# A change to a kernel

A Trainium2 kernel in raw Bass. Each change is traced through the code before it is run; then its result is given, and at the end why.

## The inputs

From the reference program:

~~~python
kernel_name = 'mk_perceiver_d1_seqx_r4_5b818a'
~~~

The reference program's inputs, by name, type and shape:

~~~text
x: float32 [2, 256, 256]
ctx_1024: float32 [2, 4096, 256]
L0_xattn_w_q: float32 [256, 1024]
L0_xattn_w_k: float32 [256, 1024]
L0_xattn_w_v: float32 [256, 1024]
L0_xattn_w_o: float32 [1024, 256]
L0_attn_wq: float32 [256, 256]
L0_attn_wk: float32 [256, 256]
L0_attn_wv: float32 [256, 256]
L0_attn_wo: float32 [256, 256]
L0_ffn_Wg: float32 [256, 8]
L0_ffn_bg: float32 [8]
L0_ffn_W1: float32 [8, 256, 256]
L0_ffn_b1: float32 [8, 256]
L0_ffn_W2: float32 [8, 256, 256]
L0_ffn_b2: float32 [8, 256]
~~~

## The kernel

This version passes the check below. Parts that the changes do not touch are left out, as marked.

~~~python
from contextlib import ExitStack
import concourse.bass as bass
from concourse import mybir
FP32 = mybir.dt.float32
FP16 = mybir.dt.float16
BF16 = mybir.dt.bfloat16
ALU = mybir.AluOpType
ACT = mybir.ActivationFunctionType
AX = mybir.AxisListType
P = 128
B, TQ, TK, D = 2, 256, 4096, 256
T = B * TQ
NT = T // P
NC = D // P
XH, XD = 16, 64
HP = XH // 2
STEPS = HP * B
SLOTS = TK // P
KCH = TK // 512
CS = 512 // P
WS = 16.0
XSCALE = XD ** -0.5 / WS
MS = 256.0
# ... lines 24 to 29 stand in the diff
MX = 3
PK = 5
PV = 6
PM = 7
K_AT = {1: 0, 4: 1, 8: 2, 11: 3, 14: 4, 17: 5, 20: 6, 23: 7}
V_AT = {2: 1, 6: 2, 10: 3, 14: 4, 18: 5, 22: 6, 26: 7, 30: 0}
# ... lines 36 to 41 stand in the diff
NV = 4
def perceiver(nc, x, ctx, wq, wk, wv, wo, aq, ak, av, ao, gw, gb, w1, b1, w2, b2, out):
    stack = ExitStack()
    def sb(name, shape, dt=FP32):
        return stack.enter_context(nc.sbuf_tensor(name, shape, dt))
    def sem(name):
        return stack.enter_context(nc.semaphore(name))
    with stack:
        ps = stack.enter_context(nc.psum_tensor("ps", [P, 8, 512], FP32))
# ... lines 51 to 56 left out
        v_sb = sb("v_sb", [P, NV, CS, P])
# ... lines 58 to 74 left out
        ident = sb("ident", [P, P])
# ... lines 76 to 84 left out
        lo32 = ctx_lo[:, :, :, :].rearrange("p b c k -> p (b c k)").bitcast(FP32)
        w1_sb = hi32[:, 0:4096].rearrange("p (e c n) -> p e c n", e=E, c=NC)
        w2_sb = hi32[:, 4096:8192].rearrange("p (e c n) -> p e c n", e=E, c=NC)
        a_raw = lo32[:, 0:2048].rearrange("p (w t n) -> p w t n", w=4, t=NC)
        aqk_T = lo32[:, 2048:4096].rearrange("p (w c h d) -> p w c h d", w=2, c=NC, h=SH)
        avo_T = lo32[:, 4096:5120].rearrange("p (w c n) -> p w c n", w=2, c=NC)
        k1_32 = k1[:, :, :, :].rearrange("p b h k -> p (b h k)").bitcast(FP32)
# ... lines 92 to 125 stand in the diff
        s_wqk = [sem("s_wqk0"), sem("s_wqk1")]
        s_wv = [sem("s_wv0"), sem("s_wv1")]
        s_wo = [sem("s_wo0"), sem("s_wo1")]
        s_k2 = [sem("s_k2a"), sem("s_k2b")]
        s_ln = sem("s_ln")
# ... lines 131 to 142 left out
        s_v = sem("s_v")
# ... lines 144 to 147 left out
        s_sum = sem("s_sum")
# ... lines 149 to 155 left out
        s_red = sem("s_red")
# ... lines 157 to 162 left out
        s_ya = sem("s_ya")
        s_ps = sem("s_ps")
        s_aw = sem("s_aw")
        s_ew = sem("s_ew")
        s_small = sem("s_small")
        s_out = sem("s_out")
        s_tc = sem("s_tc")
        s_vec = sem("s_vec")
        s_vone = sem("s_vone")
        s_at = sem("s_at")
        s_ac = sem("s_ac")
        s_y = sem("s_y")
        s_x1 = sem("s_x1")
        s_qk = sem("s_qk")
# ... lines 177 to 192 stand in the diff
        s_ge = sem("s_ge")
        s_bt = sem("s_bt")
        s_bc = sem("s_bc")
# ... lines 196 to 198 left out
        s_dv = sem("s_dv")
# ... lines 200 to 212 left out
        def first_step(hp, b):
            return isinstance(hp, int) and hp == 0 and b == 0
# ... lines 215 to 227 stand in the diff
            sp.dma_start(w1_sb.rearrange("p e c n -> p (e c) n"),
                         w1.rearrange("e (c p) n -> p (e c) n", p=P)).then_inc(s_ew, 16)
# ... lines 230 to 260 stand in the diff
                    i = nc.gpsimd.memset(aqk_T[:, w, c, :, SD:32], 0.0)
# ... lines 262 to 273 stand in the diff
                    for t in range(NT):
# ... lines 275 to 300 stand in the diff
                if i >= 2:
                    pe.wait_ge(s_qx, i - 1)
                for c in range(NC):
                    mm = pe.matmul(ps[:, bank, :],
                                   aqk_T[:, w, c, 4 * g:4 * g + 4, :].rearrange("p h d -> p (h d)"),
                                   xnT[:, c, :], start=(c == 0), stop=(c == NC - 1))
                mm.then_inc(s_qk, 1)
            def lengths(i):
# ... lines 309 to 356 stand in the diff
            for t in range(NT):
                for c in range(NC):
                    mm = pe.matmul(ps[:, t, 0:D], xnT[:, c, t * P:(t + 1) * P], avo_T[:, 1, c, :],
                                   start=(c == 0), stop=(c == NC - 1))
                mm.then_inc(s_y, 1)
            pe.wait_ge(s_small, 64)
            pe.transpose(ps[:, 7, 0:E * NC], b1_raw[:, :], ident[0:E * NC, 0:E * NC]).then_inc(s_bt, 1)
            pe.wait_ge(s_ln, 3 * LN)
# ... lines 365 to 374 left out
            pe.wait_ge(s_x1, NT)
            pe.wait_ge(s_bc, 1)
            def hidden(i):
# ... lines 378 to 382 left out
                                   xnT[:, c, :], start=(c == 0), stop=(c == NC - 1))
                mm.then_inc(s_h, 1)
# ... lines 385 to 391 stand in the diff
                pe.wait_ge(s_hm, i + 1)
                for t in range(NT):
                    mm = pe.matmul(ps[:, t, 0:D], hid_m[:, i % 2, t * P:(t + 1) * P],
                                   w2_sb[:, e, it, :], start=False, stop=(i == E * NC - 1))
                mm.then_inc(s_y, 1)
            pe.wait_ge(s_g, 10)
# ... lines 398 to 404 stand in the diff
            for i in range(E * NC + 1):
                if i < E * NC:
                    hidden(i)
                if i >= 1:
                    outer(i - 1)
        def root_of_variance(act, part):
# ... lines 411 to 426 stand in the diff
                    nc.scalar.activation(xnT[:, c, :], ps[:, bank + c, :], ACT.Copy).then_inc(s_xc, 1)
            root_of_variance(act, 1)
            take_xnT(NC, 4)
            act.wait_ge(s_vp, NT)
            act.wait_ge(s_vone, 2)
            for t in range(NT):
# ... lines 433 to 439 stand in the diff
                    act.wait_ge(s_nm, i - 1)
                nc.scalar.activation(square[:, i % 2, :], ps[:, 4 + i % 2, :], ACT.Square) \
                    .then_inc(s_sq, 1)
            def rows(i):
                w, g = divmod(i, 4)
                act.wait_ge(s_nm, i + 1)
                if w == 0:
                    nc.scalar.activation(qx[:, g, :], ps[:, 4 + i % 2, :], ACT.Identity,
                                         bias=vecs[:, 1:2]).then_inc(s_qx, 1)
                else:
                    nc.scalar.activation(kx[:, g, :], ps[:, 4 + i % 2, :], ACT.Identity,
                                         bias=vecs[:, 0:1], scale=vecs[:, 4:5]).then_inc(s_qx, 1)
            for i in range(9):
                if i < 8:
# ... lines 454 to 476 stand in the diff
            nc.scalar.activation(b1_T[:, :], ps[:, 7, 0:E * NC], ACT.Copy).then_inc(s_bc, 1)
            take_xnT(3 * NC, 4)
            act.wait_ge(s_g, 2)
# ... lines 480 to 485 stand in the diff
                if i >= 2:
# ... lines 487 to 492 stand in the diff
                    dve.wait_ge(s_y, count(t))
# ... lines 494 to 551 stand in the diff
                return v.unsqueeze(2).to_broadcast([P, NT, E])
            dve.wait_ge(s_gl, 1)
            logits = ps[:, 6, 0:NT * E].rearrange("p (t e) -> p t e", e=E)
            nc.vector.tensor_reduce(gs[:, 0, :], logits, AX.X, ALU.max).then_inc(s_g, 1)
            dve.wait_ge(s_g, 1)
            nc.vector.tensor_tensor(lg[:, :, :], logits, per_token(gs[:, 0, :]), ALU.subtract) \
                .then_inc(s_g, 1)
            dve.wait_ge(s_ge, 1)
            nc.vector.tensor_reduce(gs[:, 1, :], ge[:, :, :], AX.X, ALU.add).then_inc(s_g, 1)
            dve.wait_ge(s_g, 3)
            nc.vector.reciprocal(gs[:, 1, :], gs[:, 1, :]).then_inc(s_g, 1)
            dve.wait_ge(s_g, 4)
            nc.vector.tensor_tensor(lg[:, :, :], ge[:, :, :], per_token(gs[:, 1, :]), ALU.mult) \
                .then_inc(s_g, 1)
            dve.wait_ge(s_g, 5)
            nc.vector.tensor_reduce(gs[:, 2, :], lg[:, :, :], AX.X, ALU.max).then_inc(s_g, 1)
            dve.wait_ge(s_g, 6)
# ... lines 569 to 575 stand in the diff
            nc.vector.tensor_reduce(gs[:, 3, :], best[:, :, :], AX.X, ALU.max).then_inc(s_g, 1)
            dve.wait_ge(s_g, 9)
            nc.vector.tensor_tensor(best[:, :, :], best[:, :, :], per_token(gs[:, 3, :]),
                                    ALU.is_equal).then_inc(s_g, 1)
            for i in range(E * NC):
# ... lines 581 to 583 left out
                if i >= 2:
                    dve.wait_ge(s_y, NT + i - 1)
                nc.vector.tensor_tensor(hid_m[:, i % 2, :], hid[:, i % 2, :], ps[:, 6 + e % 2, :],
                                        ALU.mult).then_inc(s_hm, 1)
# ... lines 588 to 590 left out
        def _(sp):
# ... lines 592 to 600 left out
            def load_wo(par, hp):
                sp.dma_start(wo_raw[:, par, :], wo[bass.ds(hp * P, P), :]).then_inc(s_wo[par], 16)
            def copy_k2(n, par):
                for half in range(2):
                    sp.wait_ge(s_kh, n * (2 * KCH) + KCH * (half + 1))
                    keys = slice(half * (TK // 2), (half + 1) * (TK // 2))
                    for h in range(2):
                        rows = slice(64 * h, 64 * h + 64)
                        sp.dma_start(k2[rows, par, h, keys], k1[rows, par, h, keys]) \
                            .then_inc(s_k2[half], 16)
            sp.dma_start(x_sb[:, :, :], x.rearrange("b (t p) c -> p (b t) c", p=P)).then_inc(s_x, 16)
            chunks = ctx.rearrange("b (n p t) c -> (b n) p t c", p=P, t=8)
            for n in range(8):
                if n >= 2:
                    sp.wait_ge(s_tp, 4 * (n - 1))
                sp.dma_start(stage[:, n % 2, :, :], chunks[n, :, :, :]).then_inc(s_ctx[n % 2], 16)
# ... lines 617 to 646 left out
        def _(pe):
# ... lines 648 to 749 left out
            def pv(g, s, n):
# ... lines 751 to 753 left out
                if s % CS == 0:
                    pe.wait_ge(s_vc, n * KCH + s // CS + 1)
# ... lines 756 to 760 left out
            def step(hp, b):
                n, more, first = step_of(hp, b), prepares(hp, b), first_step(hp, b)
                for s in range(SLOTS):
# ... lines 764 to 778 left out
                    elif s in V_AT and more:
                        project_v(0, n + 1, 1 - b)
                    if s == SUM_AT and not first:
# ... lines 782 to 787 stand in the diff
            pe.wait_ge(s_xc, NC)
            pe.wait_ge(s_tl, 16)
            project_q(0, 0)
            for j in range(KCH):
# ... lines 792 to 811 left out
            pe.wait_ge(s_ya, STEPS - 1)
# ... lines 813 to 816 left out
        def _(act):
            def split_k(n, par):
                act.wait_ge(s_wqk[par], load_count(n, par, 32))
                at_least(act, s_k, (n - 1) * KCH)
                nc.scalar.activation(wk_hi[:, par, :, :], wqk_raw[:, par, 1, :, :], ACT.Copy,
                                     scale=WS).then_inc(s_wkh, 1)
            def split_v(n, par):
                act.wait_ge(s_wv[par], load_count(n, par, 16))
                at_least(act, s_v, (n - 1) * KCH)
                nc.scalar.activation(wv_hi[:, par, :, :], wv_raw[:, par, :, :], ACT.Copy,
                                     scale=WS).then_inc(s_wvh, 1)
# ... lines 828 to 834 left out
            def take_k(j, n, par):
                act.wait_ge(s_k, n * KCH + j + 1)
                for h in range(2):
                    rows = slice(64 * h, 64 * h + 64)
                    nc.scalar.activation(k1[rows, par, h, 512 * j:512 * (j + 1)], ps[rows, PK, :],
                                         ACT.Copy).then_inc(s_kh, 1)
            def take_v(j, n):
                act.wait_ge(s_v, n * KCH + j + 1)
                nc.scalar.activation(v_sb[:, j % NV, :, :],
                                     ps[:, PV, :].rearrange("p (t n) -> p t n", t=CS),
                                     ACT.Copy).then_inc(s_vc, 1)
            def take_max(n, par):
                act.wait_ge(s_mt, n + 1)
                nc.scalar.activation(q2[64:P, par, 0, :], ps[64:P, PM, 0:TQ], ACT.Copy,
                                     scale=1.0 / MS)
                nc.scalar.activation(q2[0:64, par, 1, :], ps[0:64, PM, 0:TQ], ACT.Copy,
                                     scale=1.0 / MS).then_inc(s_mr, 1)
            def context(n):
                for g in range(4 * n, 4 * n + 4):
                    c, half = divmod(g % 4, 2)
# ... lines 855 to 858 left out
            def step(hp, b):
                n, more = step_of(hp, b), prepares(hp, b)
                for s in range(SLOTS):
# ... lines 862 to 866 left out
                    nc.scalar.activation(probs[:, s % NP, :, :],
                                         ps[:, SC + s % 2, :].rearrange("p (h q) -> p h q", h=2),
                                         ACT.Exp, scale=XSCALE).then_inc(s_exp, 1)
# ... lines 870 to 877 left out
                    elif s in V_AT and more:
                        take_v(0, n + 1)
                    if s == SPLIT_K_AT and not (isinstance(hp, int) and hp == HP - 1):
# ... lines 881 to 886 stand in the diff
                nc.scalar.activation(xnT[:, c, :], ps[:, MX + c, :], ACT.Copy).then_inc(s_xc, 1)
# ... lines 888 to 909 left out
        def _(dve):
            def layernorm(part):
                done = [LN * part]
                def link(i):
                    done[0] += 1
                    i.then_inc(s_ln, 1)
                    dve.wait_ge(s_ln, done[0])
# ... lines 917 to 923 left out
                dve.wait_ge(s_sd, part + 1)
# ... lines 925 to 984 left out
            def normalise(n):
                dve.wait_ge(s_sum, n + 1)
                nc.vector.reciprocal(o_rec[:, :], ps[:, PM, 0:TQ]).then_inc(s_rs, 1)
                dve.wait_ge(s_or, n + 1)
                dve.wait_ge(s_rs, n + 1)
                at_least(dve, s_yx, n)
                nc.vector.tensor_tensor(o_norm[:, :], o_raw[:, :], o_rec[:, :], ALU.mult) \
                    .then_inc(s_on, 1)
            def add_output(n, par):
# ... lines 994 to 996 left out
                nc.vector.tensor_tensor(rows, rows, ps[:, PM, :], ALU.add).then_inc(s_ya, 1)
            def step(hp, b):
                n, more, first = step_of(hp, b), prepares(hp, b), first_step(hp, b)
# ... lines 1000 to 1032 left out
            maxima(NU - 2, 0)
            maxima(NU - 1, 0)
            take_max(0)
# ... lines 1036 to 1041 stand in the diff
                step(hp, 0)
                step(hp, 1)
            step(HP - 1, 0)
            step(HP - 1, 1)
            take_output(STEPS - 1, STEPS * SLOTS - 1)
            normalise(STEPS - 1)
            add_output(STEPS - 1, 1)
            dve.wait_ge(s_ya, STEPS)
            tail_dve(dve, layernorm)
        @block.gpsimd
        def _(pool):
            nc.gpsimd.memset(ident[:, :], 0.0).then_inc(s_const, 1)
            nc.gpsimd.memset(sixteen[:, :], WS).then_inc(s_const, 1)
            pool.wait_ge(s_const, 2)
            nc.gpsimd.affine_select(out=ident[:, :], in_=ident[:, :], compare_op=ALU.not_equal,
                                    fill=1.0, base=0, pattern=[[-1, P]], channel_multiplier=1) \
                .then_inc(s_const, 1)
# ... lines 1059 to 1064 stand in the diff
                pairs = [probs[:, i:i + 2, :, :].rearrange("p k h q -> p (k h q)")
                         for i in range(0, NP, 2)]
                for s in range(3, SLOTS, 2):
                    pool.wait_ge(s_exp, slot_of(hp, b, s) + 1)
                    if s == 3:
                        at_least(pool, s_sum, n - 1)
                    else:
                        pool.wait_ge(s_ps, summed(n, s - 2))
                    nc.gpsimd.tensor_tensor(total, pairs[0] if s == 3 else total,
                                            pairs[s // 2 % (NP // 2)], ALU.add).then_inc(s_ps, 1)
            step(0, 0)
# ... lines 1076 to 1101 left out
~~~

## The check

Each version is built for the chip and then run in the instruction-level simulator with its race detector on. The run must end, and the outputs must be finite and agree with the reference within bounds. A version can fail by a data race, a semaphore race, a deadlock, NaN or inf, wrong values, a read of memory that it has not written, or a refusal by the build. The simulator fills memory that was never written with NaN and refuses most reads of bytes that still belong to an earlier tile.

## Change 1, to the kernel above

~~~diff
--- before.py
+++ after.py
@@ -24,6 +24,9 @@
 SH, SD = 16, 16
 E, F = 8, 256
 EPS = 1e-5
+IQ = 7
+DV = 7
+TC = 10
 LN = 9
 SC = 0
 ACC = 2
@@ -36,6 +39,8 @@
 MAX_AT = {3: 0, 5: 1, 6: 2, 7: 3, 10: 4, 11: 5, 13: 6, 15: 7, 16: 8, 18: 9, 19: 10, 21: 11, 22: 12,
           24: 13, 25: 14, 27: 15}
 Q_AT, SUM_AT, Y_AT, M_AT = 0, 5, 9, 30
+TURN_AT = {20: 0, 23: 1, 27: 2, 29: 3}
+TURN_BANK = (MX, MX + 1, PK, MX)
 SPLIT_K_AT, SPLIT_V_AT = 16, 12
 NU = 2 * KCH
 NP = 8
@@ -92,34 +97,42 @@
         k2_32 = k2[:, :, :, :].rearrange("p b h k -> p (b h k)").bitcast(FP32)
         qx = k1_32[:, 0:2048].rearrange("p (g t) -> p g t", g=4)
         kx = k1_32[:, 2048:4096].rearrange("p (g t) -> p g t", g=4)
-        dq = k1_32[:, 4096:6144].rearrange("p (g t) -> p g t", g=4)
-        dk = k1_32[:, 6144:8192].rearrange("p (g t) -> p g t", g=4)
-        ratio = k2_32[:, 0:2048].rearrange("p (n h q) -> p n h q", n=2, h=4)
-        root0 = k2_32[:, 2048:4096].rearrange("p (n h q) -> p n h q", n=2, h=4)
-        root2 = k2_32[:, 4096:6144].rearrange("p (n h q) -> p n h q", n=2, h=4)
-        square = k2_32[:, 6144:7168].rearrange("p (n t) -> p n t", n=2)
+        rq = k1_32[:, 4096:6144].rearrange("p (g t) -> p g t", g=4)
+        rk = k1_32[:, 6144:8192].rearrange("p (g t) -> p g t", g=4)
+        square = lo32[:, 5120:6144].rearrange("p (n t) -> p n t", n=2)
+        inv = lo32[:, 6144:6656]
+        inv_t = lo32[:, 6656:7168]
         p32 = probs[:, :, :, :].rearrange("p n h q -> p (n h q)")
-        weight = p32[:, 0:4096].rearrange("p (n k h q) -> p n k h q", n=2, k=2, h=4)
+        ratio = lo32[:, 0:4096].rearrange("p (n k h q) -> p n k h q", n=2, k=2, h=4)
+        root = p32[:, 0:4096].rearrange("p (n k h q) -> p n k h q", n=2, k=2, h=4)
+        weight = k2_32[:, 0:8192].rearrange("p (g k h q) -> p g k h q", g=4, k=2, h=4)
+        o_T = lo32[:, 5120:5632].rearrange("p (n q) -> p n q", n=2)
         hid = k2_32[:, 0:1024].rearrange("p (n t) -> p n t", n=2)
         hid_m = k2_32[:, 1024:2048].rearrange("p (n t) -> p n t", n=2)
         s32 = psums[:, :, :, :, :].rearrange("p b h k q -> p (b h k q)")
-        vx = s32[:, 0:NT * SH * (SD + 1)].rearrange("p (t h d) -> p t h d", t=NT, h=SH)
-        orec = s32[:, 1536:1600].rearrange("p (b t h) -> p b t h", b=B, t=2)
-        sel = sb("sel", [P, 3, P])
+        vx = s32[:, 0:2048].rearrange("p (t h d) -> p t h d", t=NT, h=SH)
+        orec = sb("orec", [P, B, 2, SH])
+        sel = sb("sel", [P, 2, P])
+        head_rows = sb("head_rows", [P, 4])
+        gather = sb("gather", [P, 240])
+        place = sb("place", [P, 4, P])
         vecs = sb("vecs", [P, 6])
-        sel_e = sb("sel_e", [E, E, P])
+        rvec = sb("rvec", [P, 10])
         ones1 = sb("ones1", [1, P])
         rank = sb("rank", [P, NT, E])
         gw_sb = sb("gw_sb", [P, NC, E])
         gb_sb = sb("gb_sb", [1, E])
-        b1_raw = sb("b1_raw", [E * NC, P])
         b1_T = sb("b1_T", [P, E * NC])
-        b2_sb = sb("b2_sb", [E, D])
         lg = sb("lg", [P, NT, E])
         ge = sb("ge", [P, NT, E])
         best = sb("best", [P, NT, E])
+        sel_b = sb("sel_b", [E, E, P], BF16)
         gs = sb("gs", [P, 4, NT])
-        best_T = sb("best_T", [E, T])
+        v32 = v_sb[:, :, :, :].rearrange("p n s d -> p (n s d)")
+        best_T = v32[0:E, 0:T]
+        best_b = v32[0:E, T:T + T // 2].bitcast(BF16)
+        b2_sb = v32[0:E, 768:768 + D]
+        b1_raw = v32[0:E * NC, 1024:1024 + P]
         s_const = sem("s_const")
         s_x = sem("s_x")
         s_ctx = [sem("s_ctx0"), sem("s_ctx1")]
@@ -177,16 +190,22 @@
         s_sq = sem("s_sq")
         s_nm = sem("s_nm")
         s_qx = sem("s_qx")
-        s_dx = sem("s_dx")
+        s_sl = sem("s_sl")
+        s_iq = sem("s_iq")
+        s_pl = sem("s_pl")
+        s_pq = sem("s_pq")
+        s_pk = sem("s_pk")
         s_vp = sem("s_vp")
         s_vx = sem("s_vx")
         s_dd = sem("s_dd")
         s_rt = sem("s_rt")
         s_r2 = sem("s_r2")
         s_ra = sem("s_ra")
-        s_iv = sem("s_iv")
+        s_lg = sem("s_lg")
         s_wt = sem("s_wt")
         s_o = sem("s_o")
+        s_oe = sem("s_oe")
+        s_ot = sem("s_ot")
         s_on2 = sem("s_on2")
         s_gl = sem("s_gl")
         s_g = sem("s_g")
@@ -215,13 +234,11 @@
         def prepares(hp, b):
             return not (isinstance(hp, int) and hp == HP - 1 and b == B - 1)
         def attn_units():
-            return [((b * 4 + g) * 2 + kt, b, g, kt) for b in range(B) for g in range(4)
-                    for kt in range(2)]
+            return [(((b * 4 + g) * 2 + kt) * 2 + jj, b * 4 + g, b, g, kt, jj) for b in range(B)
+                    for g in range(4) for kt in range(2) for jj in range(2)]
         def tail_sp(sp):
             sp.dma_start(gw_sb[:, :, :], gw.rearrange("(c p) e -> p c e", p=P)).then_inc(s_small, 16)
             sp.dma_start(gb_sb[:, :], gb.rearrange("(a e) -> a e", a=1)).then_inc(s_small, 16)
-            sp.dma_start(b1_raw[:, :], b1.rearrange("e (i p) -> (e i) p", p=P)).then_inc(s_small, 16)
-            sp.dma_start(b2_sb[:, :], b2).then_inc(s_small, 16)
             sp.wait_ge(s_v, (STEPS - 1) * KCH)
             for i, w in enumerate((aq, ak, av, ao)):
                 sp.dma_start(a_raw[:, i, :, :], w.rearrange("(t p) n -> p t n", p=P)).then_inc(s_aw, 16)
@@ -230,31 +247,44 @@
             sp.wait_ge(s_v, STEPS * KCH)
             sp.dma_start(w2_sb.rearrange("p e c n -> p (e c) n"),
                          w2.rearrange("e (c p) n -> p (e c) n", p=P)).then_inc(s_ew, 16)
+            sp.wait_ge(s_sum, STEPS)
+            sp.dma_start(b1_raw[:, :], b1.rearrange("e (i p) -> (e i) p", p=P)).then_inc(s_small, 16)
+            sp.dma_start(b2_sb[:, :], b2).then_inc(s_small, 16)
             sp.wait_ge(s_x1, 2 * NT)
             sp.dma_start(out.rearrange("b (t p) c -> p (b t) c", p=P), x_sb[:, :, :]).then_inc(s_out, 16)
             sp.wait_ge(s_out, 16)
-        def tail_pool(pool):
-            nc.gpsimd.memset(sel[:, :, :], 0.0).then_inc(s_tc, 1)
-            nc.gpsimd.memset(sel_e[:, :, :], 0.0).then_inc(s_tc, 1)
+        def tail_constants(pool):
+            for i, tile in enumerate((sel[:, :, :], sel_b[:, :, :], gather[:, :], place[:, :, :])):
+                nc.gpsimd.memset(tile, 0.0).then_inc(s_tc, 1)
+                pool.wait_ge(s_tc, i + 1)
             nc.gpsimd.memset(ones1[:, :], 1.0).then_inc(s_tc, 1)
-            pool.wait_ge(s_tc, 3)
-            for i, r in enumerate((16, 17, 0)):
-                nc.gpsimd.memset(sel[:, i, r:P:32], 1.0).then_inc(s_tc, 1)
-                pool.wait_ge(s_tc, 4 + 3 * i)
-                nc.gpsimd.affine_select(out=sel[:, i, r:P:32], in_=sel[:, i, r:P:32],
-                                        compare_op=ALU.is_ge, fill=0.0, base=0, pattern=[[-32, 4]],
-                                        channel_multiplier=1).then_inc(s_tc, 1)
-                pool.wait_ge(s_tc, 5 + 3 * i)
-                nc.gpsimd.affine_select(out=sel[:, i, r:P:32], in_=sel[:, i, r:P:32],
-                                        compare_op=ALU.is_ge, fill=0.0, base=15, pattern=[[32, 4]],
-                                        channel_multiplier=-1).then_inc(s_tc, 1)
-                pool.wait_ge(s_tc, 6 + 3 * i)
-            nc.gpsimd.affine_select(out=sel_e[:, :, :], in_=sel_e[:, :, :], compare_op=ALU.not_equal,
+            done = 5
+            nc.gpsimd.memset(head_rows[:, :], 1.0).then_inc(s_tc, 1)
+            for base, step, mult in ((0, -32, 1), (15, 32, -1)):
+                done += 1
+                pool.wait_ge(s_tc, done)
+                nc.gpsimd.affine_select(out=head_rows[:, :], in_=head_rows[:, :],
+                                        compare_op=ALU.is_ge, fill=0.0, base=base,
+                                        pattern=[[step, 4]], channel_multiplier=mult) \
+                    .then_inc(s_tc, 1)
+            pool.wait_ge(s_tc, done + 1)
+            for i, r in enumerate((16, 17)):
+                nc.gpsimd.tensor_copy(sel[:, i, r:P:32], head_rows[:, :])
+            nc.gpsimd.tensor_copy(gather[:, 112:128].rearrange("p (j r) -> p j r", r=4),
+                                  head_rows[:, :].unsqueeze(2).to_broadcast([P, 4, 4]))
+            for g in range(4):
+                nc.gpsimd.tensor_tensor(
+                    place[:, g, :].rearrange("p (j r) -> p j r", r=32)[:, :, 0:4],
+                    ident[:, 16 * g:16 * g + 16].rearrange("p (j r) -> p j r", r=4),
+                    ident[:, 64 + 16 * g:80 + 16 * g].rearrange("p (j r) -> p j r", r=4), ALU.add)
+            nc.gpsimd.affine_select(out=sel_b[:, :, :], in_=sel_b[:, :, :], compare_op=ALU.not_equal,
                                     fill=1.0, base=0, pattern=[[-1, E], [0, P]],
                                     channel_multiplier=1).then_inc(s_tc, 1)
+            pool.wait_ge(s_tc, done + 2)
             for e in range(E):
                 i = nc.gpsimd.memset(rank[:, :, e], float(E - e))
             i.then_inc(s_tc, 1)
+        def tail_pool(pool):
             pool.wait_ge(s_v, (STEPS - 1) * KCH)
             for w in range(2):
                 for c in range(NC):
@@ -262,12 +292,43 @@
             i.then_inc(s_vone, 1)
             pool.wait_ge(s_sum, STEPS)
             for t in range(NT):
-                i = nc.gpsimd.memset(vx[:, t, :, SD:SD + 1], 1.0)
+                nc.gpsimd.memset(vx[:, t, :, SD:SD + 1], 1.0)
+                i = nc.gpsimd.memset(vx[:, t, :, SD + 1:32], 0.0)
             i.then_inc(s_vone, 1)
-            for i in range(len(attn_units())):
-                pool.wait_ge(s_r2, i + 1)
-                nc.gpsimd.tensor_tensor(root2[:, i % 2, :, :], root0[:, i % 2, :, :],
-                                        root2[:, i % 2, :, :], ALU.add).then_inc(s_ra, 1)
+            for gg in range(8):
+                pool.wait_ge(s_r2, gg + 1)
+                if gg >= 4:
+                    pool.wait_ge(s_o, gg - 3)
+                nc.gpsimd.tensor_tensor(
+                    weight[:, gg % 4, :, :, :].rearrange("p k h q -> p (k h q)"),
+                    root[:, gg % 2, :, :, :].rearrange("p k h q -> p (k h q)"),
+                    ratio[:, gg % 2, :, :, :].rearrange("p k h q -> p (k h q)"),
+                    ALU.add).then_inc(s_ra, 1)
+        def turn_weights(pe, w):
+            if w == 0:
+                pe.wait_ge(s_aw, 4 * 16)
+                pe.wait_ge(s_red, STEPS * NU)
+            if w == 3:
+                pe.wait_ge(s_ac, 1)
+            for c in range(NC):
+                for t in range(NC):
+                    mm = pe.transpose(ps[:, TURN_BANK[w], (NC * c + t) * P:(NC * c + t + 1) * P],
+                                      a_raw[:, w, t, c * P:(c + 1) * P], ident[:, :])
+            mm.then_inc(s_at, 1)
+        def take_turned(act, w):
+            act.wait_ge(s_at, w + 1)
+            if w < 2:
+                if w == 0:
+                    act.wait_ge(s_vone, 1)
+                nc.scalar.activation(
+                    aqk_T[:, w, :, :, 0:SD].rearrange("p c h d -> p (c h) d"),
+                    ps[:, TURN_BANK[w], :].rearrange("p (h d) -> p h d", d=SD),
+                    ACT.Copy).then_inc(s_ac, 1)
+            else:
+                if w == 2:
+                    act.wait_ge(s_v, STEPS * KCH)
+                nc.scalar.activation(avo_T[:, w - 2, :, :].rearrange("p c n -> p (c n)"),
+                                     ps[:, TURN_BANK[w], :], ACT.Copy).then_inc(s_ac, 1)
         def tail_pe(pe):
             def transposes(src, bank):
                 for c in range(NC):
@@ -275,26 +336,17 @@
                         mm = pe.transpose(ps[:, bank + c, t * P:(t + 1) * P],
                                           src[:, t, c * P:(c + 1) * P], ident[:, :])
                     mm.then_inc(s_xt, 1)
-            pe.wait_ge(s_aw, 4 * 16)
+            pe.wait_ge(s_ln, 2 * LN)
+            pe.wait_ge(s_ac, 4)
             pe.wait_ge(s_or, STEPS)
-            for w in range(4):
-                for c in range(NC):
-                    for t in range(NC):
-                        mm = pe.transpose(ps[:, w, (NC * c + t) * P:(NC * c + t + 1) * P],
-                                          a_raw[:, w, t, c * P:(c + 1) * P], ident[:, :])
-                mm.then_inc(s_at, 1)
-            pe.wait_ge(s_ln, 2 * LN)
-            pe.wait_ge(s_ya, STEPS)
             transposes(xn, 4)
             pe.wait_ge(s_xc, 2 * NC)
-            pe.wait_ge(s_ac, 4)
             for t in range(NT):
                 for c in range(NC):
                     mm = pe.matmul(ps[:, t, 0:D], xnT[:, c, t * P:(t + 1) * P], avo_T[:, 0, c, :],
                                    start=(c == 0), stop=(c == NC - 1))
                 mm.then_inc(s_vp, 1)
-            pe.wait_ge(s_tc, 14)
-            pe.wait_ge(s_vone, 1)
+            pe.wait_ge(s_tc, TC)
             def qk(i):
                 w, g = divmod(i, 4)
                 bank = 4 + i % 2
@@ -309,48 +361,69 @@
                 w, g = divmod(i, 4)
                 pe.wait_ge(s_sq, i + 1)
                 pe.matmul(ps[:, 4 + i % 2, :], sel[:, w, :], square[:, i % 2, :],
-                          start=False, stop=True, skip_group_check=True)
-                if i >= 2:
-                    pe.wait_ge(s_dx, i - 1)
-                pe.matmul(ps[:, 6 + i % 2, :], sel[:, 2, :], square[:, i % 2, :],
-                          start=True, stop=True).then_inc(s_nm, 1)
+                          start=False, stop=True, skip_group_check=True).then_inc(s_nm, 1)
+                mm = pe.matmul(ps[:, 6, :], gather[:, 112 - 16 * i:240 - 16 * i], square[:, i % 2, :],
+                               start=(i == 0), stop=(i == 7))
+                mm.then_inc(s_sl, 1)
             for i in range(9):
                 if i < 8:
                     qk(i)
                 if i >= 1:
                     lengths(i - 1)
+            pe.wait_ge(s_iq, IQ)
+            pe.wait_ge(s_qx, 8)
+            for g in range(4):
+                for w in range(2):
+                    if g >= 1:
+                        pe.wait_ge((s_pq, s_pk)[w], g)
+                    rows = slice(64 * w, 64 * w + 64)
+                    pe.matmul(ps[:, 4 + w, :], place[rows, g, :], inv[rows, :],
+                              start=True, stop=True).then_inc(s_pl, 1)
             pe.wait_ge(s_vx, NT)
-            def distances(i, b, g, kt):
-                if i == 0:
-                    pe.wait_ge(s_qx, 8)
-                    pe.wait_ge(s_dx, 8)
-                else:
-                    pe.wait_ge(s_rt, 3 * i)
+            def distances(m, b, g, kt, jj):
+                if m == 0:
+                    pe.wait_ge(s_pq, 4)
+                    pe.wait_ge(s_pk, 4)
+                if m >= 2:
+                    pe.wait_ge(s_rt, 2 * (m - 1))
                 keys = slice((2 * b + kt) * P, (2 * b + kt + 1) * P)
-                for half, left, right in ((0, kx, qx), (1, dk, dq)):
-                    for j in range(4):
+                for half, left, right in ((0, kx, qx), (1, rk, rq)):
+                    for j in (2 * jj, 2 * jj + 1):
                         mm = pe.matmul(ps[:, j, half * TQ:(half + 1) * TQ],
                                        left[32 * j:32 * j + 32, g, keys],
                                        right[32 * j:32 * j + 32, g, b * TQ:(b + 1) * TQ],
                                        start=True, stop=True)
                 mm.then_inc(s_dd, 1)
-            def average(i, b, g):
-                pe.wait_ge(s_wt, i + 1)
-                for j in range(4):
-                    for t in range(2):
-                        for kt in range(2):
-                            col = (4 * g + j) * (SD + 1)
-                            mm = pe.matmul(ps[:, 4 + 2 * b + t, col:col + SD + 1],
-                                           weight[:, g % 2, kt, j, t * P:(t + 1) * P],
-                                           vx[:, 2 * b + kt, 4 * g + j, :],
-                                           start=(kt == 0), stop=(kt == 1))
+            def average(gg, b, g):
+                pe.wait_ge(s_wt, gg + 1)
+                if gg >= 2:
+                    pe.wait_ge(s_oe, gg - 1)
+                for kt in range(2):
+                    for j in range(4):
+                        mm = pe.matmul(ps[32 * j:32 * j + 32, 4 + gg % 2, 0:TQ],
+                                       vx[:, 2 * b + kt, 4 * g + j, :], weight[:, g, kt, j, :],
+                                       start=(kt == 0), stop=(kt == 1))
                 mm.then_inc(s_o, 1)
-            units = attn_units()
-            for n, (i, b, g, kt) in enumerate(units):
-                distances(i, b, g, kt)
-                if i >= 2 and kt == 0:
-                    average(i - 1, *units[n - 1][1:3])
-            average(15, B - 1, 3)
+            def turn_average(gg, b, g):
+                pe.wait_ge(s_oe, gg + 1)
+                if gg == 4:
+                    pe.wait_ge(s_on2, 1)
+                for t in range(2):
+                    mm = pe.transpose(ps[:, 6 + t, g * P:(g + 1) * P], o_T[:, gg % 2, t * P:(t + 1) * P],
+                                      ident[:, :])
+                mm.then_inc(s_ot, 1)
+            for m, gg, b, g, kt, jj in attn_units():
+                distances(m, b, g, kt, jj)
+                if b == 1 and kt == 1 and jj == 1:
+                    average(g, 0, g)
+                    if g >= 1:
+                        turn_average(g - 1, 0, g - 1)
+            turn_average(3, 0, 3)
+            for g in range(4):
+                average(4 + g, 1, g)
+                if g >= 1:
+                    turn_average(3 + g, 1, g - 1)
+            turn_average(7, 1, 3)
             pe.wait_ge(s_on2, B)
             transposes(xn, 0)
             pe.wait_ge(s_xc, 3 * NC)
@@ -385,7 +458,7 @@
                 if it == 0:
                     if e >= 2:
                         pe.wait_ge(s_hm, NC * (e - 1))
-                    pe.matmul(ps[:, 6 + e % 2, :], sel_e[:, e, :], best_T[:, :],
+                    pe.matmul(ps[:, 6 + e % 2, :], sel_b[:, e, :], best_b[:, :],
                               start=True, stop=True).then_inc(s_bt, 1)
             def outer(i):
                 e, it = divmod(i, NC)
@@ -398,7 +471,7 @@
             for t in range(NT):
                 mm = pe.transpose(ps[0:E, 7, t * P:(t + 1) * P], best[:, t, :], ident[:, :])
             mm.then_inc(s_bt, 1)
-            pe.wait_ge(s_bc, 2)
+            pe.wait_ge(s_bc, 3)
             for t in range(NT):
                 pe.matmul(ps[:, t, 0:D], best_T[:, t * P:(t + 1) * P], b2_sb[:, :],
                           start=True, stop=False)
@@ -411,16 +484,6 @@
             act.wait_ge(s_ln, LN * part + 3)
             nc.scalar.activation(rstd[:, :], var[:, :], ACT.Sqrt).then_inc(s_sd, 1)
         def tail_act(act):
-            act.wait_ge(s_at, 2)
-            act.wait_ge(s_vone, 1)
-            for w in range(2):
-                nc.scalar.activation(
-                    aqk_T[:, w, :, :, 0:SD].rearrange("p c h d -> p (c h) d"),
-                    ps[:, w, :].rearrange("p (h d) -> p h d", d=SD), ACT.Copy).then_inc(s_ac, 1)
-            act.wait_ge(s_at, 4)
-            for w in range(2):
-                nc.scalar.activation(avo_T[:, w, :, :].rearrange("p c n -> p (c n)"), ps[:, 2 + w, :],
-                                     ACT.Copy).then_inc(s_ac, 1)
             def take_xnT(base, bank):
                 act.wait_ge(s_xt, base + NC)
                 for c in range(NC):
@@ -433,7 +496,6 @@
                 nc.scalar.activation(vx[:, t, :, 0:SD],
                                      ps[:, t, 0:D].rearrange("p (h d) -> p h d", d=SD),
                                      ACT.Copy).then_inc(s_vx, 1)
-            act.wait_ge(s_vec, 1)
             def squares(i):
                 act.wait_ge(s_qk, i + 1)
                 if i >= 2:
@@ -454,23 +516,31 @@
                     squares(i)
                 if i >= 1:
                     rows(i - 1)
-            def roots(i):
-                act.wait_ge(s_rt, 3 * i + 3)
-                if i >= 2:
-                    act.wait_ge(s_wt, i - 1)
-                nc.scalar.activation(root0[:, i % 2, :, :], ratio[:, i % 2, :, :], ACT.Sqrt, scale=2.0)
-                nc.scalar.activation(root2[:, i % 2, :, :], ratio[:, i % 2, :, :], ACT.Sqrt, scale=2.0,
-                                     bias=vecs[:, 5:6]).then_inc(s_r2, 1)
-            def weights(i, g, kt):
-                act.wait_ge(s_iv, i + 1)
-                if i >= 4 and kt == 0:
-                    act.wait_ge(s_o, i // 2 - 1)
-                nc.scalar.activation(weight[:, g % 2, kt, :, :], root0[:, i % 2, :, :], ACT.Square) \
-                    .then_inc(s_wt, 1)
-            units = attn_units()
-            for n, (i, b, g, kt) in enumerate(units):
-                roots(i)
-                weights(i, g, kt)
+            for g in range(4):
+                act.wait_ge(s_pl, 2 * g + 1)
+                nc.scalar.activation(rq[:, g, :], ps[:, 4, :], ACT.Copy).then_inc(s_pq, 1)
+            def flat(v):
+                return v.rearrange("p k h q -> p (k h q)")
+            def roots(gg):
+                act.wait_ge(s_rt, 8 * (gg + 1))
+                if gg >= 2:
+                    act.wait_ge(s_ra, gg - 1)
+                nc.scalar.activation(flat(root[:, gg % 2, :, :, :]), flat(ratio[:, gg % 2, :, :, :]),
+                                     ACT.Sqrt, scale=2.0)
+                nc.scalar.activation(flat(ratio[:, gg % 2, :, :, :]), flat(ratio[:, gg % 2, :, :, :]),
+                                     ACT.Sqrt, scale=2.0, bias=vecs[:, 5:6]).then_inc(s_r2, 1)
+            def weights(gg, g):
+                act.wait_ge(s_ra, gg + 1)
+                nc.scalar.activation(flat(weight[:, g, :, :, :]), flat(weight[:, g, :, :, :]),
+                                     ACT.Ln).then_inc(s_lg, 1)
+                act.wait_ge(s_lg, gg + 1)
+                nc.scalar.activation(flat(weight[:, g, :, :, :]), flat(weight[:, g, :, :, :]),
+                                     ACT.Exp, scale=-2.0).then_inc(s_wt, 1)
+            for b in range(B):
+                for g in range(4):
+                    roots(4 * b + g)
+                for g in range(4):
+                    weights(4 * b + g, g)
             take_xnT(2 * NC, 0)
             root_of_variance(act, 2)
             act.wait_ge(s_bt, 1)
@@ -480,6 +550,7 @@
             nc.scalar.activation(ge[:, :, :], lg[:, :, :], ACT.Exp).then_inc(s_ge, 1)
             act.wait_ge(s_bt, 2)
             nc.scalar.activation(best_T[:, :], ps[0:E, 7, :], ACT.Copy).then_inc(s_bc, 1)
+            nc.scalar.activation(best_b[:, :], ps[0:E, 7, :], ACT.Copy).then_inc(s_bc, 1)
             act.wait_ge(s_bc, 1)
             for i in range(E * NC):
                 act.wait_ge(s_h, i + 1)
@@ -487,6 +558,37 @@
                     act.wait_ge(s_hm, i - 1)
                 nc.scalar.activation(hid[:, i % 2, :], ps[:, 4 + i % 2, :], ACT.Gelu,
                                      bias=b1_T[:, i:i + 1]).then_inc(s_hg, 1)
+        def row_vectors(dve):
+            done = [0]
+            def link(i):
+                done[0] += 1
+                i.then_inc(s_dv, 1)
+                dve.wait_ge(s_dv, done[0])
+            def ones_at(out, columns):
+                return nc.vector.tensor_reduce(out, columns, AX.XY if len(columns.shape) > 2 else AX.X,
+                                               ALU.add)
+            for i, r in enumerate((16, 17)):
+                ones_at(vecs[:, i:i + 1], ident[:, r:P:32])
+            ones_at(vecs[:, 3:4], ident[:, :].rearrange("p (j d) -> p j d", d=32)[:, :, 0:SD])
+            nc.vector.memset(vecs[:, 5:6], 2.0)
+            for r in range(4):
+                ones_at(rvec[:, r:r + 1], ident[:, r:P:4])
+            ones_at(rvec[:, 4:5], ident[:, 0:64])
+            link(ones_at(rvec[:, 5:6], ident[:, 64:P]))
+            nc.vector.tensor_scalar(vecs[:, 4:5], vecs[:, 3:4], -3.0, 1.0, ALU.mult, ALU.add)
+            r0, r1, r2, r3, rq_, rk_ = (rvec[:, i:i + 1] for i in range(6))
+            sign, value, first, temp = (rvec[:, i:i + 1] for i in range(6, 10))
+            nc.vector.tensor_tensor(first, r0, r1, ALU.add)
+            link(nc.vector.tensor_tensor(temp, r2, r3, ALU.add))
+            nc.vector.tensor_scalar(value, rk_, 1e6, rq_, ALU.mult, ALU.add).then_inc(s_vec, 1)
+            dve.wait_ge(s_vec, 1)
+            link(nc.vector.tensor_tensor(value, value, temp, ALU.mult))
+            link(nc.vector.tensor_tensor(temp, r2, r3, ALU.subtract))
+            link(nc.vector.tensor_tensor(sign, rk_, rq_, ALU.subtract))
+            link(nc.vector.tensor_tensor(temp, temp, sign, ALU.mult))
+            link(nc.vector.tensor_tensor(sign, r0, r1, ALU.subtract))
+            nc.vector.tensor_tensor(sign, sign, temp, ALU.add).then_inc(s_vec, 1)
+            assert done[0] == DV
         def tail_dve(dve, layernorm):
             def residual(part, count):
                 for t in range(NT):
@@ -494,58 +596,60 @@
                     nc.vector.tensor_tensor(x_sb[:, t, :], x_sb[:, t, :], ps[:, t, 0:D], ALU.add) \
                         .then_inc(s_x1, 1)
                 dve.wait_ge(s_x1, NT * (part + 1))
-            dve.wait_ge(s_const, 5)
-            for i, r in enumerate((16, 17, 0)):
-                nc.vector.tensor_reduce(vecs[:, i:i + 1], ident[:, r:P:32], AX.X, ALU.add)
-            nc.vector.tensor_reduce(vecs[:, 3:4], ident[:, :].rearrange("p (j d) -> p j d", d=32)
-                                    [:, :, 0:SD], AX.XY, ALU.add).then_inc(s_dv, 1)
-            nc.vector.memset(vecs[:, 5:6], 2.0)
-            dve.wait_ge(s_dv, 1)
-            nc.vector.tensor_scalar(vecs[:, 4:5], vecs[:, 3:4], -3.0, 1.0, ALU.mult, ALU.add) \
-                .then_inc(s_vec, 1)
             layernorm(1)
-            for i in range(8):
-                w, g = divmod(i, 4)
-                dve.wait_ge(s_nm, i + 1)
-                if i == 0:
-                    dve.wait_ge(s_vec, 1)
-                nc.vector.tensor_scalar((dq, dk)[w][:, g, :], ps[:, 6 + i % 2, :], -1.0,
-                                        vecs[:, 2:3], ALU.mult, ALU.add).then_inc(s_dx, 1)
-            def ratios(i):
-                dve.wait_ge(s_dd, i + 1)
-                if i >= 2:
-                    dve.wait_ge(s_r2, i - 1)
-                nc.vector.tensor_scalar(ratio[:, i % 2, :, :], ps[:, 0:4, TQ:2 * TQ], 1e-6, None,
-                                        ALU.max).then_inc(s_rt, 1)
-                dve.wait_ge(s_rt, 3 * i + 1)
-                nc.vector.reciprocal(ratio[:, i % 2, :, :], ratio[:, i % 2, :, :]).then_inc(s_rt, 1)
-                dve.wait_ge(s_rt, 3 * i + 2)
-                nc.vector.scalar_tensor_tensor(ratio[:, i % 2, :, :], ps[:, 0:4, 0:TQ], 0.0,
-                                               ratio[:, i % 2, :, :], ALU.max, ALU.mult) \
+            done = [0]
+            def link(i):
+                done[0] += 1
+                i.then_inc(s_iq, 1)
+                dve.wait_ge(s_iq, done[0])
+            dve.wait_ge(s_sl, 8)
+            link(nc.vector.tensor_scalar(inv, ps[:, 6, :], -1.0, 1.0, ALU.mult, ALU.add))
+            link(nc.vector.tensor_scalar(inv_t, inv, 0.0, 1e-18, ALU.is_equal, ALU.mult))
+            link(nc.vector.tensor_tensor(inv, inv, inv_t, ALU.add))
+            link(nc.vector.reciprocal(inv, inv))
+            link(nc.vector.tensor_scalar(inv, inv, rvec[:, 6:7], 0.0, ALU.mult, ALU.max))
+            link(nc.vector.tensor_scalar(inv_t, inv, 0.0, rvec[:, 7:8], ALU.is_gt, ALU.mult))
+            link(nc.vector.scalar_tensor_tensor(inv, inv, rvec[:, 8:9], inv_t, ALU.mult, ALU.add))
+            for g in range(4):
+                dve.wait_ge(s_pl, 2 * g + 2)
+                nc.vector.tensor_copy(rk[:, g, :], ps[:, 5, :]).then_inc(s_pk, 1)
+            def ratios(m, gg, kt, jj):
+                dve.wait_ge(s_dd, m + 1)
+                if kt == 0 and jj == 0 and gg >= 2:
+                    dve.wait_ge(s_ra, gg - 1)
+                heads = slice(2 * jj, 2 * jj + 2)
+                part = ratio[:, gg % 2, kt, heads, :]
+                nc.vector.tensor_scalar(part, ps[:, heads, 0:TQ], 0.0, None, ALU.max) \
                     .then_inc(s_rt, 1)
-            def inverses(i):
-                dve.wait_ge(s_ra, i + 1)
-                nc.vector.reciprocal(root0[:, i % 2, :, :], root2[:, i % 2, :, :]).then_inc(s_iv, 1)
-            def normalise(b, base):
-                dve.wait_ge(s_o, 4 * (b + 1))
-                o = ps[:, 4 + 2 * b:6 + 2 * b, 0:SH * (SD + 1)].rearrange("p t (h d) -> p t h d", h=SH)
+                dve.wait_ge(s_rt, 2 * m + 1)
+                nc.vector.scalar_tensor_tensor(part, ps[:, heads, TQ:2 * TQ], 1e6, part,
+                                               ALU.min, ALU.mult).then_inc(s_rt, 1)
+            def take_average(gg):
+                dve.wait_ge(s_o, gg + 1)
+                if gg >= 2:
+                    dve.wait_ge(s_ot, gg - 1)
+                nc.vector.tensor_copy(o_T[:, gg % 2, :], ps[:, 4 + gg % 2, 0:TQ]).then_inc(s_oe, 1)
+            def normalise(b):
+                dve.wait_ge(s_ot, 4 * (b + 1))
+                o = ps[:, 6:8, :].rearrange("p t (h d) -> p t h d", h=SH)
                 for t in range(2):
                     i = nc.vector.reciprocal(orec[:, b, t, :], o[:, t, :, SD])
                 i.then_inc(s_dv, 1)
-                dve.wait_ge(s_dv, base + 1)
+                dve.wait_ge(s_dv, DV + b + 1)
                 for t in range(2):
                     i = nc.vector.tensor_tensor(
                         xn[:, 2 * b + t, :].rearrange("p (h d) -> p h d", h=SH), o[:, t, :, 0:SD],
                         orec[:, b, t, :].unsqueeze(2).to_broadcast([P, SH, SD]), ALU.mult)
                 i.then_inc(s_on2, 1)
-            ratios(0)
-            for i in range(16):
-                if i + 1 < 16:
-                    ratios(i + 1)
-                inverses(i)
-                if i == 9:
-                    normalise(0, 1)
-            normalise(1, 2)
+            for m, gg, b, g, kt, jj in attn_units():
+                ratios(m, gg, kt, jj)
+                if b == 1 and kt == 0 and jj == 0 and g >= 1:
+                    take_average(g - 1)
+            take_average(3)
+            normalise(0)
+            for gg in range(4, 8):
+                take_average(gg)
+            normalise(1)
             residual(0, lambda t: t + 1)
             layernorm(2)
             def per_token(v):
@@ -569,7 +673,7 @@
             nc.vector.tensor_tensor(best[:, :, :], lg[:, :, :], per_token(gs[:, 2, :]), ALU.is_equal) \
                 .then_inc(s_g, 1)
             dve.wait_ge(s_g, 7)
-            dve.wait_ge(s_tc, 14)
+            dve.wait_ge(s_tc, TC)
             nc.vector.tensor_tensor(best[:, :, :], best[:, :, :], rank[:, :, :], ALU.mult) \
                 .then_inc(s_g, 1)
             dve.wait_ge(s_g, 8)
@@ -782,6 +886,8 @@
                         sums(n - 1, 1 - b, n + 1 if more else None)
                     if s == Y_AT and not first:
                         project_o(n - 1, 1 - b)
+                    if s in TURN_AT and not more:
+                        turn_weights(pe, TURN_AT[s])
             transposes_x()
             for n in range(4):
                 transposes_ctx(n)
@@ -881,6 +987,8 @@
                         split_k(n + 2, b)
                     if s == SPLIT_V_AT and more:
                         split_v(n + 1, 1 - b)
+                    if s in TURN_AT and not more:
+                        take_turned(act, TURN_AT[s])
             root_of_variance(act, 0)
             act.wait_ge(s_xt, NC)
             for c in range(NC):
@@ -1036,6 +1144,8 @@
             split_k(1, 1)
             for n in range(4, 8):
                 context(n)
+            dve.wait_ge(s_const, 5)
+            row_vectors(dve)
             step(0, 0)
             step(0, 1)
             with dve.Fori(1, HP - 1) as hp:
@@ -1059,6 +1169,8 @@
             for h in range(2):
                 pool.wait_ge(s_const, 3 + h)
                 nc.gpsimd.memset(k2[64 - 64 * h:P - 64 * h, :, h, :], MS).then_inc(s_const, 1)
+            pool.wait_ge(s_const, 5)
+            tail_constants(pool)
             def step(hp, b):
                 n = step_of(hp, b)
                 total = psums[:, b, :, :, :].rearrange("p k h q -> p (k h q)")
~~~

### Trace

1. The diff, in order.
 - Constants: `IQ`, `DV`, `TC`, `TURN_AT`, `TURN_BANK`.
 - Views: `ratio`, `square`, `inv`, `inv_t`, `o_T` in `lo32`; `root` in `p32`; `weight` in `k2_32`; `best_T`, `best_b`, `b2_sb`, `b1_raw` in `v_sb`; `vx` widened. New tiles: `orec`, `head_rows`, `gather`, `place`, `rvec`, `sel_b`.
 - Semaphores: `s_dx` and `s_iv` go; `s_sl`, `s_iq`, `s_pl`, `s_pq`, `s_pk`, `s_lg`, `s_oe`, `s_ot` come.
 - SP: `b1_raw` and `b2_sb` load after `s_sum` reaches STEPS.
 - Pool: `tail_constants` moves to the front; `tail_pool` adds the roots into `weight`.
 - `turn_weights` and `take_turned` move into the last `step`, banks 3, 4, 5, 3.
 - PE tail: gather, place, distances, averages, turned averages, bf16 gate selector.
 - ACT tail: roots, Ln and Exp. DVE: `row_vectors`, inverse chain, `ratios`, `take_average`, `normalise`.

2. Do the views fit? `vx` is 4*16*32 = 2048 words; `psums` holds B times the pool's flattened `total`, 2*(2*2*256) = 2048. `ratio` and `root` each take 2*2*4*256 = 4096 words. In `lo32`, `square` is 5120:6144, `inv` 6144:6656, `inv_t` 6656:7168, all past `avo_T`, which ends at 5120. In `v32`, 0:512, 512:768, 768:1024 and 1024:1152 are disjoint inside 4*4*128 = 2048. New tiles cost 256+16+960+2048+40+2048 = 5368 bytes per partition; 8192 are released (`sel` 512, `sel_e` 4096, `b1_raw` 512, `b2_sb` 1024, `best_T` 2048). Space shrinks.

3. Does `TC = 10` match? Four memsets give 1 to 4, `ones1` 5, `head_rows` 6, its two selects 7 and 8, `sel_b` 9, `rank` 10. `done` is 7 after the loop, so the waits are for 8 and 9. The writes into `sel`, `gather` and `place` follow the wait for 8 and precede the increment to 10. The count agrees.

4. Does `DV = 7` match? The links in `row_vectors` are: the last `ones_at`, `temp`, `value`, `temp`, `sign`, `temp`, `sign`: seven. `normalise` waits for 8 and 9. The inverse chain has seven links and `IQ` is 7. All agree.

5. Is `square` overwritten while the gather matmul still reads it? `s_nm` now rises on the `sel` matmul, before the gather matmul. `squares(2)` waits for `s_nm` 1 and also `s_qk` 3. PE issues qk(2) after lengths(0), whose gather matmul read slot 0, and the Trainium skill (TensorE page) states that matmuls start and complete in program order. The same holds for i = 7: qk(7) follows lengths(5). The `s_qk` wait closes it.

6. Does the gather slice reach the right rows? For i = 0 it is 112:240, so columns 112..127 land at outputs 0..15; for i = 7 it is 0:128, outputs 112..127. Bank 6 accumulates from start at i = 0 to stop at i = 7, and DVE reads it only after `s_sl` 8. It holds.

7. Does turning the weights clash on banks? Only the step with `not more`, hp = 7 and b = 1, executes it. w = 0 waits for `s_aw` 64 and `s_red` STEPS*NU; w = 3 reuses bank 3 after `s_ac` 1. Bank 5 held keys whose ACT copy precedes the last step's exponentials, and for whose DVE read PE's `scores` waits through `s_kl` at slot 0. No bank clash appears.

8. Who satisfies the waits in `take_turned`? At slot 20 ACT has issued the exponential of slot 20, then runs `take_turned(act, 0)`: `act.wait_ge(s_at, 1)` and `if w == 0: act.wait_ge(s_vone, 1)`. The first is fed by PE at its slot 20. The first `s_vone` increment is in `tail_pool`, on the last `aqk_T` memset: `i.then_inc(s_vone, 1)`. Where does the pool stand then?

9. The pool's `step` runs `for s in range(3, SLOTS, 2)` with `pool.wait_ge(s_exp, slot_of(hp, b, s) + 1)`. In the last step s goes 3, 5, ..., 19, 21, ..., 31. With 32 slots a step and n = 15, s = 21 needs `s_exp` 15*32 + 22 = 502, and s = 31 needs 512. ACT has issued exponentials only up to slot 20, so `s_exp` stops at 501. The pool finishes s = 19 and blocks at s = 21.

10. Could `tail_pool` be reached before the pool's last step? Its call is among the left-out lines, but its body decides the place. After the `aqk_T` memsets the same function runs `pool.wait_ge(s_sum, STEPS)`, then overwrites `psums` through `vx`. The sixteenth sum consumes the pool's sixteenth total in `psums`, produced by the last `step`. Placed earlier, the pool would wait for a sum that depends on its own later work, and the passing version already contained this wait. The function therefore follows the last step.

11. Could another increment meet `s_vone` 1? The printed increments are two, both in `tail_pool`; `tail_constants` raises only `s_tc`. In the old code the wait was in `tail_act`, after all 512 exponentials, so the pool could pass s = 31 and reach its memset. The move puts the wait 11 exponentials too early.

12. The cycle is: ACT at slot 20 waits for `s_vone` 1; the pool's memset sits behind its s = 21 addition; that addition waits for exponential 21; that exponential sits behind ACT's wait. The Trainium skill's PSUM page calls the ScalarE and GpSimdE queues strict FIFO, so neither later instruction can overtake its blocked predecessor. PE cannot help, since it raises neither semaphore.

13. Remaining places: `weight` slots 4 to 7 wait for `s_o` gg-3; `root` reuse waits for `s_ra` gg-1; `o_T` reuse waits for `s_ot` gg-1; average banks wait for `s_oe` gg-1. `distances(m)` waits for 2*(m-1) of `s_rt`, covering m-2, which used the same two banks. No earlier failure appears, and all of this lies beyond the blocked slot.

14. Weighing: the counts, views and bank hand-offs checked hold. The wait for `s_vone` inside the last attention step closes a cycle between ACT and the pool on every schedule. The forecast is a hang at slot 20 of the last step, before any tail arithmetic is reached.

Verdict before the run: it deadlocks (chance of passing: 4 in 100).

### Result

The version deadlocked.

~~~text
DeadlockException: Deadlock detected!
simulate(): machine quiescent with 41 timeline(s) still parked — deadlock:
  core 0 I-193: parked on SemWait { wait: SyncWait { sync_type: semaphore, id: 125, ant_name: Some("s_v"), wait_mode: sem_ge_imm, wait_value: Some(128), wait_reg: None }, receive_overhead_ns: 0 }
  core 0 I-4196: parked on SemWait { wait: SyncWait { sync_type: semaphore, id: 135, ant_name: Some("s_exp"), wait_mode: sem_ge_imm, wait_value: Some(502), wait_reg: None }, receive_overhead_ns: 29 }
~~~

## Trying a fix

Step 12 found this cycle, with the pool's `s_exp` wait for 502, the count that I-4196 awaits; I-193 awaits `s_v` 128, likely SP. ACT must be freed from `s_vone` 1. Zeroing the padding on ACT supplies that without relying on the pool's left-out step calls; `s_vone` then ends at 1.

~~~diff
--- before.py
+++ after.py
@@ -286,9 +286,4 @@
             i.then_inc(s_tc, 1)
         def tail_pool(pool):
-            pool.wait_ge(s_v, (STEPS - 1) * KCH)
-            for w in range(2):
-                for c in range(NC):
-                    i = nc.gpsimd.memset(aqk_T[:, w, c, :, SD:32], 0.0)
-            i.then_inc(s_vone, 1)
             pool.wait_ge(s_sum, STEPS)
             for t in range(NT):
@@ -319,6 +314,8 @@
             act.wait_ge(s_at, w + 1)
             if w < 2:
-                if w == 0:
-                    act.wait_ge(s_vone, 1)
+                nc.scalar.activation(
+                    aqk_T[:, w, :, :, SD:32].rearrange("p c h d -> p (c h) d"),
+                    ps[:, TURN_BANK[w], :].rearrange("p (h d) -> p h d", d=SD),
+                    ACT.Copy, scale=0.0)
                 nc.scalar.activation(
                     aqk_T[:, w, :, :, 0:SD].rearrange("p c h d -> p (c h) d"),
@@ -492,5 +489,5 @@
             take_xnT(NC, 4)
             act.wait_ge(s_vp, NT)
-            act.wait_ge(s_vone, 2)
+            act.wait_ge(s_vone, 1)
             for t in range(NT):
                 nc.scalar.activation(vx[:, t, :, 0:SD],
~~~

ACT now needs only `s_at` from PE, whose transposes already follow the last reads of the aliased context half. Both padding writes precede the copies that raise `s_ac`, which PE awaits before using `aqk_T`. The finite turned weights times zero give zero. The remaining `s_vone` increment matches the lowered wait. The main risk is a numeric, race or bank fault in the long new tail, never reached before; its traced waits appear consistent. Chance of passing: 77 in 100.

The patched version passed the check.

The run confirms that ACT's `s_vone` wait at slot 20 closed the cycle and that ACT can zero the padding; the patched version was not run on a chip. It cures the fault and gives up the pool's zeroing beside ACT's other work. For w = 2, the forecast's "needs only `s_at`" is false: `act.wait_ge(s_v, STEPS * KCH)` also stands there. The messages name no engine. That I-4196 is the pool's wait is not shown by the count 502, since left-out code may wait for the same count. That I-193 is SP's fits the printed `sp.wait_ge(s_v, STEPS * KCH)`; ACT's printed waits for that count stand behind its blocked slot. No hunk was tested alone.

## Why change 1 failed

The rule that decides the case is the code's own order of waits on in-order queues: an engine may not wait for an increment that stands behind work which needs that engine's later instructions. The Trainium skill's PSUM page calls the ScalarE and GpSimdE queues strict FIFO, so a chip would hang as well (not run). Before the change, ACT's wait stood in `tail_act`, after all 512 exponentials.

The trace in hindsight. Steps 8, 9 and 11 decided it, and they hold. Step 13 is false in "`weight` slots 4 to 7": `weight` has four slots, 0 to 3, and the waits on `s_o` for gg - 3 apply to groups 4 to 7, which reuse them. Step 10 placed the left-out call of `tail_pool` by argument, partly from an unprinted sum's use of `psums`; the deadlock bears that placement out. The hand-offs of step 13 lay beyond the blocked slot, so the failing run did not test them; the patched version ran through them and passed.

To carry over. When a wait moves from a tail into a running loop, find the increment's place in its own engine's stream and check that nothing before it needs work the waiting engine issues after the new wait.
